# A change to a kernel

A Trainium2 kernel in Tile. Each change is traced through the code before it is run; then its result is given, and at the end why.

## The inputs

From the reference program:

~~~python
kernel_name = 'mk_cond_resid_d1_seqx_r2_c37050'
_drawn_inputs = setup_inputs
def setup_inputs(seed: int=0):
    np.random.seed(seed)
    _w = jnp.asarray
    def _rec_inputs():
        import jax
        import jax.numpy as jnp
        _rk = jax.random.key(seed)
        x = 7.22e-05 + 1 * jax.random.normal(jax.random.fold_in(_rk, 1), (8, 512, 1024), jnp.float32)
        _lenS = 512 - jax.random.randint(jax.random.fold_in(_rk, 7), (8,), 0, max(1, 512 // 4) + 1, jnp.int32)
        _lenS2 = 512 - jax.random.randint(jax.random.fold_in(_rk, 8), (8,), 0, max(1, 512 // 4) + 1, jnp.int32)
        cond_2048 = jax.random.bernoulli(jax.random.fold_in(_rk, 11), 0.5063, (8, 1024)).astype(jnp.float32)
        return (x, cond_2048)
    x, cond_2048 = _rec_inputs()
    def _L0_cond_setup():
        import jax, jax.numpy as jnp
        import numpy as np
        NH = 8
        NEG = -1e+30
        key = jax.random.key(seed)
        k1, k2, k3, k4 = jax.random.split(key, 4)
        B, D, T = (4, 512, 1024)
        x = jax.random.normal(k1, (B, D, T), dtype=jnp.float32)
        mask = jax.random.randint(k2, (B, T), 0, 2).astype(jnp.float32)
        lim = float(np.sqrt(6.0 / (D + D)))
        Wq = jax.random.uniform(k3, (D, D), dtype=jnp.float32, minval=-lim, maxval=lim)
        Wo = jax.random.uniform(k4, (D, D), dtype=jnp.float32, minval=-lim, maxval=lim)
        return {'x': x, 'mask': mask, 'Wq': Wq, 'Wo': Wo}
    _L0_cond_all = _L0_cond_setup()
    _L0_cond_in = {k: v for k, v in _L0_cond_all.items() if k in ('Wq', 'Wo')}
    del _L0_cond_all
    return {'x': x, 'cond_2048': cond_2048, 'L0_cond_Wq': _L0_cond_in['Wq'], 'L0_cond_Wo': _L0_cond_in['Wo']}
def setup_inputs(seed=0):
    import zlib
    import numpy as np
    out = dict(_drawn_inputs(seed))
    spreads = {}
    factors = {}
    for name, (base, spread) in spreads.items():
        noise = np.random.default_rng([zlib.crc32(name.encode()), seed]).standard_normal(out[name].shape)
        drawn = base * np.exp(spread * noise) if base else spread * noise
        out[name] = jnp.asarray(drawn.astype(out[name].dtype))
    for name, factor in factors.items():
        out[name] = (out[name] * factor).astype(out[name].dtype)
    return out
~~~

## The kernel

This version passes the check below. Parts that the changes do not touch are left out, as marked.

~~~python
import math
from collections import defaultdict, deque
from contextlib import ExitStack
import concourse.bass as bass
import concourse.tile as tile
from concourse import mybir
from concourse.masks import make_identity
from concourse._compat import with_exitstack
F32 = mybir.dt.float32
I32 = mybir.dt.int32
AF = mybir.ActivationFunctionType
ALU = mybir.AluOpType
# ... lines 13 to 18 left out
Q = 32
SHORT = 536
LONG = 576
TINY = 1e-26
@with_exitstack
def attention_of_all_tokens(ctx, tc, x, mask, out, ident, wqT, woT):
    nc = tc.nc
    B, D, T = x.shape
    P = 128
    DK = D // NH
    SCALE = 1.0 / math.sqrt(DK)
    ND = D // P
    NT = T // P
# ... lines 32 to 34 left out
    A = P // Q
    sb = ctx.enter_context(tc.tile_pool(name="gsb", bufs=2))
# ... lines 37 to 63 left out
    def prep_tasks(b, pr):
# ... lines 65 to 89 left out
        def values():
# ... lines 91 to 99 left out
        if (b, pr) not in vds:
# ... lines 101 to 108 left out
    es, rs, sums, ris, tes, rbs, cTs, avs = {}, {}, {}, {}, {}, {}, {}, {}
    def scores(u):
        b, pr, h, c = u
# ... lines 112 to 134 left out
        es[u] = e
    def turn(u):
        b, pr, h, c = u
# ... lines 138 to 144 left out
        b, pr, h = head
        nm = "%d_%d_%d" % head
        ri = ris.pop(head)
        pt = bank(f"pr_{nm}")
# ... lines 149 to 159 left out
    def attend(head, part):
        b, pr, h = head
        nm = "%d_%d_%d" % head
# ... lines 163 to 166 left out
        for g in range(part * A // 2, (part + 1) * A // 2):
            for t in range(NT):
                m = t % 2
                for a in range(A):
                    nc.tensor.matmul(
                        av[a][m * DK : (m + 1) * DK, 0 : NT * Q],
                        v4[a * Q : (a + 1) * Q, :, A * t + g],
                        r[a * Q : (a + 1) * Q, A * t + g, :, :].rearrange("p c j -> p (c j)"),
# ... lines 175 to 179 left out
        rows = slice(h * DK, (h + 1) * DK)
        if h == 0:
            tes[b, pr] = [
                sb.tile([P, NT, A, Q], F32, tag=f"te{m}", name=f"te{m}_{nm}", bufs=1)
                for m in range(2)
            ]
            cTs[b, pr] = [
# ... lines 187 to 189 left out
        for a in range(A):
            for m in range(2):
                nc.scalar.copy(
                    te[m][rows, :, a, :],
                    av[a][m * DK : (m + 1) * DK, 0 : NT * Q].rearrange("p (c j) -> p c j", j=Q),
# ... lines 195 to 197 left out
        for n in range(NN):
            cols = slice(n * NB, (n + 1) * NB)
            nc.gpsimd.tensor_tensor(
                flat[0][rows, cols], flat[0][rows, cols], flat[1][rows, cols], ALU.add
            )
            nc.gpsimd.tensor_tensor(
                cTs[b, pr][n][rows, :], flat[0][rows, cols], rbs[b, pr][rows, cols], ALU.mult
            )
        if h == 1 and pr == ND - 1:
            outs.extend(lambda ec=ec, n=n: output(b, ec, n) for n in range(NN) for ec in range(ND))
    def output(b, ec, n):
        nm = f"{b}_{ec}_{n}"
        cols = slice(n * NB, (n + 1) * NB)
        xr = sb.tile([P, NB], F32, tag="xr", name=f"xr_{nm}")
        nc.sync.dma_start(xr, x[b, ec * P : (ec + 1) * P, cols])
        po = bank(f"po_{nm}")
        for dc in range(ND):
            nc.tensor.matmul(
                po,
                woT[:, dc, ec * P : (ec + 1) * P],
                cTs[b, dc][n],
                start=(dc == 0),
                stop=(dc == ND - 1),
            )
        o = sb.tile([P, NB], F32, tag="o", name=f"o_{nm}")
        nc.scalar.copy(o, po)
        nc.gpsimd.tensor_tensor(o, o, xr, ALU.add)
        nc.scalar.dma_start(out[b, ec * P : (ec + 1) * P, cols], o)
    order = [(b, pr) for b in range(B) for pr in range(ND)]
    heads = [(b, pr, h) for b, pr in order for h in range(2)]
    preps, outs = deque(), deque()
    with tc.manual_schedule():
# ... lines 230 to 235 left out
        last = None
        for i in range(len(heads) + 1):
            head = heads[i] if i < len(heads) else None
            before = heads[i - 1] if i else None
            if head:
# ... lines 241 to 245 left out
                elif pr == ND - 2 and b + 1 < B:
                    load_batch(b + 1)
                    load_mask(b + 1)
            for s in range(NT // 2):
                for c in (2 * s, 2 * s + 1):
                    if head:
                        scores((*head, c))
                    if last:
                        turn(last)
                        if last[3] == NT - 1:
                            invert(last[:3])
                    last = (*head, c) if head else None
# ... lines 258 to 270 left out
def attention_of_kept_tokens(ctx, tc, x, mask, wq, wo, out, ident, wqT, woT, verdict, flag):
    nc = tc.nc
    B, D, T = x.shape
    P = 128
    DK = D // NH
    SCALE = 1.0 / math.sqrt(DK)
    ND = D // P
    NT = T // P
    NB = 512
    NN = T // NB
    A = P // Q
    K = D // Q
    NQ = 4
    TA = T // A
    NC = -(-LONG // P)
    LAST = NC - 1
    LP = LAST * P
    W = NC * P
# ... lines 289 to 300 stand in the diff
    ps = ctx.enter_context(tc.tile_pool(name="fps", bufs=2, space=PSUM))
    dr = ctx.enter_context(tc.tile_pool(name="fdr", bufs=2, space=DRAM))
    keep = ctx.enter_context(tc.tile_pool(name="keep", bufs=1))
    within = keep.tile([P, Q], F32, name="within")
    share_of_one = keep.tile([P, 1], F32, name="share_of_one")
    key = keep.tile([P, NC], F32, name="key")
    kept = keep.tile([P, B], F32, name="kept")
    origin = keep.tile([P, NT], I32, name="origin")
    block_origin = keep.tile([P, B, NT], I32, name="block_origin")
    pads = keep.tile([P, B, NC], F32, name="pads")
    pens = keep.tile([P, B, NC], F32, name="pens")
    blanks = keep.tile([P, B, NC], F32, name="blanks")
    low = keep.tile([P, 2, LAST], F32, name="low")
    lowest = keep.tile([P, DK], F32, name="lowest")
    sums = [keep.tile([P, 2, NC], F32, name=f"sums_{i}") for i in range(2)]
    ris = [keep.tile([P, Q], F32, name=f"ris_{i}") for i in range(2)]
    homes = [keep.tile([B * NT, P], F32, name=f"home_{i}") for i in range(2)]
# ... lines 318 to 320 left out
    rows_of_x = [dr.tile([T + 1, D], F32, name=f"xd_{b}", bufs=1) for b in range(B)]
    def banks(name, tag="t"):
        return ps.tile([P, 2, NB], F32, tag=tag, name=name, bufs=2 if tag == "s" else 1)
    def flip(to, block, r):
        nc.tensor.matmul(to, block, ident[heads[r], heads[r]], start=True, stop=True)
    behind = mybir.DependencyInfo(mybir.DependencyClass.Sync, mybir.DependencyReason.DATA)
    reads = {}
    def follow(mm, read):
        if read:
            tc.add_manual_dep(mm.ins, read, behind, reason="other row tiles' banks")
# ... lines 331 to 343 left out
    def load_piece(b, i, queue=None):
        half, a = divmod(i, A)
        if i == 0:
            xs[b] = sb.tile([P, K, TA], F32, tag="x", name=f"x_{b}", bufs=2)
        ks = slice(half * K // 2, (half + 1) * K // 2)
        (queue or nc.sync).dma_start(
            xs[b][a * Q : (a + 1) * Q, ks, :], by_quarters(x[b])[a][:, ks, :]
        )
    def load_natural(b, r, to):
        features = x[b].rearrange("(d p) t -> d p t", d=ND)
        for d in range(ND):
            nc.sync.dma_start(to[:, d, :], features[d][:, r * NB : (r + 1) * NB])
    def turn_first(i, pt, x0):
        r, at = divmod(i * P, NB)
# ... lines 358 to 361 left out
        tag = "oc" if i < 3 else "xin"
        xt = sb.tile([P, D], F32, tag=tag, name=f"xt_0_{i}", bufs=3 if i < 3 else NC)
        nc.scalar.copy(xt, pt[:, i % 2, :])
        nc.gpsimd.dma_start(rows_of_x[0][i * P : (i + 1) * P, :], xt)
    def turn(b, i):
        n = NT // NQ
        xt = sb.tile([P, n, D], F32, tag="xt", name=f"xt_{b}_{i}", bufs=2)
        nc.vector.transpose(
            xt.rearrange("p i (k f) -> p i k f", f=Q),
# ... lines 371 to 377 left out
    def add_features(b, i):
        if i == 0:
            xbars[b] = sb.tile([P, K], F32, tag="xbar", name=f"xbar_{b}")
        ks = slice(i * K // NQ, (i + 1) * K // NQ)
        nc.vector.tensor_reduce(xbars[b][:, ks], xs[b][:, ks, :], axis=AX.X, op=ALU.add)
    def place_ranks(b):
        rank = sb.tile([P, T], F32, tag="rank", name=f"rank_{b}", bufs=1)
        found = sb.tile([P, NC], F32, tag="found", name=f"found_{b}")
        if b:
            source = sb.tile([P, NC], I32, tag="source", name=f"source_{b}")
        else:
            source = keep.tile([P, NC], I32, name="source_0")
# ... lines 390 to 396 left out
    def search(b, i):
        rank, found, source = searches[b]
        junk = sb.tile([P, T], F32, tag="junk", name=f"junk_{b}_{i}", bufs=1)
        col = slice(i, i + 1)
        n = T - i * P
        nc.vector.tensor_scalar(
            junk[:, :n], rank[:, i * P :], key[:, col], 0.0, ALU.is_le, ALU.add, accum_out=found[:, col]
        )
        nc.vector.tensor_scalar(source[:, col], found[:, col], float(i * P), None, ALU.add)
    def gather(b, i):
# ... lines 407 to 409 left out
        xin = sb.tile([P, D], F32, tag="xin", name=f"xin_{b}_{i}", bufs=NC)
# ... lines 411 to 417 left out
    def place_columns(b):
        if b not in xcs:
            xcs[b] = sb.tile([P, ND, NK + 1], F32, tag="xc", name=f"xc_{b}", bufs=2)
        return xcs[b]
    def collect(b, i, pt, at=256):
        n = sizes[i]
        xin, xc = xins[b][i], place_columns(b)
        for d in range(ND):
            for r in range(n // DK):
                for c in range(2):
                    flip(
                        pt[heads[c], r, at + d * DK : at + (d + 1) * DK],
                        xin[heads[r], d * P + c * DK : d * P + (c + 1) * DK],
                        r,
                    )
        def end(copy=nc.vector.tensor_copy):
            if i < LAST:
                copy(
# ... lines 436 to 453 left out
    def put_mean(b, pt, wide):
        xc = place_columns(b)
        at = 384
# ... lines 457 to 466 left out
        def end():
            half = sb.tile([P, ND], F32, tag="half", name=f"half_{b}")
# ... lines 469 to 481 left out
    def project(pair, sweep, read=None):
        b, pr = pair
# ... lines 484 to 503 left out
        copy = nc.scalar.copy(qT[:, :NK].rearrange("p (s k) -> p s k", s=2), pq[:, :, :KH])
# ... lines 505 to 507 left out
        b, pr = pair
# ... lines 509 to 538 left out
    def turn_last_values(pair, pt):
# ... lines 540 to 543 left out
        def end():
            copy = nc.vector.tensor_copy(
# ... lines 546 to 567 left out
        b, pr = pair
# ... lines 569 to 581 left out
        b, pr = pair
# ... lines 583 to 588 left out
    es, rbs, cTs, avs, begun = {}, {}, {}, {}, set()
    def scores(pair, c):
        qT, nm = qTs[pair], "%d_%d_%d" % (*pair, c)
        acc = sums[pair[1] % 2]
        if c < LAST:
            e = sb.tile([P, 2, 2, KH], F32, tag="e", name=f"e_{nm}", bufs=4)
            s = [banks(f"s_{nm}_{h}", "s") for h in range(2)]
            for hf in range(2):
                for h in range(2):
                    for r in range(2):
                        to = slice(r * DK, (r + 1) * DK)
                        at = c * P + r * DK
                        nc.tensor.matmul(
                            s[h][to, hf, :KH],
                            qT[heads[h], at : at + DK],
                            qT[heads[h], hf * KH : (hf + 1) * KH],
# ... lines 605 to 607 left out
            of = [t[:, :, :KH] for t in s]
        else:
            e = sb.tile([P, 2, KH], F32, tag="el", name=f"el_{nm}")
            s = banks(f"s_{nm}", "s")
            for h in range(2):
                for hf in range(2):
                    to = slice(hf * DK, (hf + 1) * DK)
                    nc.tensor.matmul(
                        s[to, h, :KH],
                        qT[heads[h], LP : LP + DK],
                        qT[heads[h], hf * KH : (hf + 1) * KH],
# ... lines 619 to 621 left out
            of = [s[:, h, :KH] for h in range(2)]
        for h in range(2):
# ... lines 624 to 631 left out
            if h == 0:
                reads["scores"] = act.ins.name
        es[pair, c] = e
    def weigh(pair, c, cross, read=None):
        v, e = vs[pair], es[pair, c]
        first = (pair, c) not in begun
        begun.add((pair, c))
        if c == 0 and first:
            avs[pair] = banks("av_%d_%d" % pair, "av")
        for r in range(2):
            rows = slice(r * DK, (r + 1) * DK)
            hf = r ^ cross
            for h in range(2):
                mm = nc.tensor.matmul(
                    avs[pair][heads[h], hf, :KH],
                    v[rows, c, heads[h]],
                    e[rows, h, hf, :] if c < LAST else e[rows, h, :],
                    start=(c == 0 and first),
                    stop=(c == LAST),
                )
                if r == h == 0:
                    follow(mm, read and reads[read])
    def weigh_behind(pair, before, c, read):
        cross = c in (2, 4)
        if c == 0:
            if before:
                weigh(before, LAST - 1, cross, read)
                weigh(before, LAST, cross)
        elif c == 1:
            weigh(pair, 0, cross)
        else:
            weigh(pair, c - 2, cross, read)
            weigh(pair, c - 1, cross)
    def place_contexts(pair):
        cTs[pair] = sb.tile([P, NK], F32, tag="cT", name="cT_%d_%d" % pair, bufs=2 * ND)
        return cTs[pair]
    def by_halves(t):
        return t[:, :NK].rearrange("p (s k) -> p s k", s=2)
    def end_values(pair):
        copy = nc.scalar.copy(by_halves(place_contexts(pair)), avs.pop(pair)[:, :, :KH])
        reads["contexts"] = copy.ins.name
    def end_values_last(pair):
        cT, av = place_contexts(pair), avs.pop(pair)
        for hf in range(2):
            cols = slice(hf * KH, (hf + 1) * KH)
            nc.vector.tensor_tensor(cT[:, cols], av[:, hf, :KH], rbs[pair][:, cols], ALU.mult)
        nc.vector.tensor_copy(cT[:, NK - 1 : NK], qms.pop(pair))
    def spread(pair, inv):
        rb = rbs[pair] = sb.tile([P, W], F32, tag="rb", name="rb_%d_%d" % pair)
        pt = banks("rb_%d" % pair[1])
        for i in range(NC):
            g, at = divmod(i, LAST)
            for h in range(2):
                nc.tensor.matmul(
                    pt[heads[h], g, at * P : (at + 1) * P],
# ... lines 687 to 691 left out
        nc.scalar.copy(rb[:, LP:], pt[:, 1, :P])
        nc.scalar.copy(rb[:, :LP], pt[:, 0, :])
    def inverses(pair):
        b, pr = pair
        acc, ri = sums[pr % 2], ris[pr % 2]
        nc.vector.tensor_tensor(
            acc, acc, shares.pop(pair).unsqueeze(1).to_broadcast([P, 2, NC]), ALU.add
# ... lines 699 to 701 left out
        inv = ri[:, : 2 * NC].rearrange("p (h c) -> p h c", h=2)
# ... lines 703 to 706 left out
    def invert(pair):
        b, pr = pair
        inverses(pair)
        rt = sb.tile([P, Q], F32, tag="rt", name=f"rt_{b}_{pr}")
        nc.vector.transpose(rt, ris[pr % 2])
        row = rows[pair] = dr.tile([2, NC, A, Q], F32, tag="row", name=f"row_{b}_{pr}")
        for a in range(A):
            nc.sync.dma_start(
                row[:, :, a, :].rearrange("h c j -> (h c) j"), rt[a * Q : a * Q + 2 * NC, :]
            )
    def load_inverses(pair):
        row = rows.pop(pair)
        rb = sb.tile([P, W], F32, tag="rb", name="rb_%d_%d" % pair)
        for h in range(2):
            nc.sync.dma_start(
                rb[h * DK : (h + 1) * DK, :],
                row[h].rearrange("c a j -> (c a j)").partition_broadcast(DK),
            )
        rbs[pair] = rb
    def sum_last(pair):
        rb = rbs[pair]
        end = rb[:, LP : LP + DK]
        nc.vector.tensor_tensor(end, end, rb[:, LP + DK : W], ALU.add)
        nc.vector.tensor_tensor(lowest, lowest, end, ALU.min)
        nc.vector.tensor_scalar(end, end, TINY, None, ALU.max)
        nc.vector.reciprocal(end, end)
    def contexts(pair):
        sum_last(pair)
        cT, rb = cTs[pair], rbs.pop(pair)
        nc.vector.tensor_tensor(cT, cT, rb[:, :NK], ALU.mult)
        nc.vector.tensor_copy(cT[:, NK - 1 : NK], qms.pop(pair))
    ods, gs, wholes, pos = {}, {}, {}, {}
    def place_outputs(b):
# ... lines 740 to 823 stand in the diff
        store_result(b, i, oc, nc.sync)
    def load_rows(b, i):
        g = sb.tile([P, D], F32, tag="g", name=f"g_{b}_{i}", bufs=NT)
        nc.sync.dma_start(g, by_tokens(rows_of_x[b][:T, :])[:, i, :])
        gs[b, i] = g
    def finish_blocks(b, i):
        if i == 0:
            wholes[b] = sb.tile([P, K, TA], F32, tag="x", name=f"whole_{b}", bufs=2)
        nc.vector.transpose(
            in_blocks(wholes[b], b)[:, i],
            gs.pop((b, i)).rearrange("p (k f) -> p k f", f=Q),
        )
    def store_whole(b, i, queue=None):
        half, a = divmod(i, A)
        ks = slice(half * K // 2, (half + 1) * K // 2)
        (queue or nc.sync).dma_start(
            by_quarters(out[b])[a][:, ks, :], wholes[b][a * Q : (a + 1) * Q, ks, :]
        )
    def fetch_last(b):
        for i in range(NT):
            tag, bufs = ("xin", NC) if i < NC else ("g", NT)
            g = sb.tile([P, D], F32, tag=tag, name=f"g_{b}_{i}", bufs=bufs)
            most = min(NK, END + (i + 1) * P)
# ... lines 847 to 853 left out
    def fetch(b, i):
        nc.gpsimd.indirect_dma_start(
# ... lines 856 to 859 left out
            compute_op=ALU.add,
        )
    residual = []
    def load_residual(r):
        t = sb.tile([P, ND, NK + 1], F32, tag="xc", name=f"residual_{r}", bufs=2)
        load_natural(B - 1, r, t[:, :, :NB])
        residual.append(t)
    def finish_tokens(b, i):
        r, at = divmod(i * P, NB)
        xr = residual[r][:, :, at : at + P]
        pt = banks(f"o_{b}_{i}", ("t", "av")[i % 2])
# ... lines 871 to 873 left out
        nc.vector.tensor_tensor(xr, o, xr, ALU.add)
# ... lines 875 to 883 left out
    def load_weights(w, nm, queue=None):
        weights[nm] = []
        for e in range(ND):
            t = sb.tile([P, D], F32, tag="g", name=f"{nm}_{e}", bufs=NT)
            (queue or nc.sync).dma_start(t, w[e * P : (e + 1) * P, :])
            weights[nm].append(t)
    def turn_weights(nm, d, pt):
        to = pt[:, d % 2, :]
        for e in range(ND):
            nc.tensor.transpose(
                to[:, e * P : (e + 1) * P], weights[nm][e][:, d * P : (d + 1) * P], ident
            )
        nc.scalar.copy(wqT[:, d, :], to)
    def turn_outputs(d):
        pt = banks(f"wo_t{d}")
        for e in range(ND):
            for r in range(2):
                for c in range(2):
                    at = d * P + c * DK
                    flip(
                        pt[heads[c], r, e * DK : (e + 1) * DK],
                        weights["wo"][e][heads[r], at : at + DK],
                        r,
                    )
        nc.scalar.copy(
            woT[:, d, :].rearrange("p (e r m) -> p r e m", e=ND, r=2),
            pt[:, :, :E].rearrange("p r (e m) -> p r e m", e=ND),
        )
    def early():
        BC = B * NT
# ... lines 914 to 932 left out
        before = keep.tile([BC, B, NT], F32, name="before")
# ... lines 934 to 943 left out
        nc.gpsimd.iota(
            key, pattern=[[P, NC]], base=0, channel_multiplier=1, allow_small_or_imprecise_dtypes=True
# ... lines 946 to 948 left out
        nc.vector.tensor_reduce(
            within, ident.rearrange("p (a f) -> p f a", a=A), axis=AX.X, op=ALU.add
        )
        seen["zero"] = keep.tile([1, D], F32, name="zero")
# ... lines 953 to 958 left out
        nc.vector.tensor_reduce(totals[:, 0:1], mrow, axis=AX.X, op=ALU.add)
        nc.vector.tensor_tensor(odd, mrow, mrow, ALU.mult)
        nc.vector.tensor_tensor(odd, odd, mrow, ALU.not_equal)
        nc.vector.tensor_reduce(totals[:, 1:2], odd, axis=AX.X, op=ALU.add)
        nc.vector.tensor_copy(spread, totals.unsqueeze(2).to_broadcast([BC, 2, P]))
        pt = banks("mcol_t")
        pr = pt[:, 1, :]
        nc.tensor.transpose(pt[:, 0, :BC], mrow, ident[:BC, :BC])
        mcol = keep.tile([P, BC], F32, name="mcol")
        nc.scalar.copy(mcol, pt[:, 0, :BC])
# ... lines 969 to 972 left out
        pk = banks("kept_t", "av")[:, 0, :]
        nc.tensor.matmul(pk[:, 0:B], spread[:, 0, :], same, start=True, stop=True)
        nc.tensor.matmul(pk[:, B : B + 1], spread[:, 1, :], ones[:BC, 0:1], start=True, stop=True)
        rank = keep.tile([BC, P], F32, name="rank_row")
        nc.scalar.copy(rank, pr[:BC, :P])
# ... lines 978 to 982 left out
        pt = banks("rank_t", "s")
# ... lines 984 to 992 left out
        nc.scalar.copy(searches[0][0].rearrange("p (r n) -> p r n", r=NN), pt)
        pt = None
        for i in range(NT):
            if i % 2 == 0:
                pt = banks(f"xt_0_{i}", ("s", "t", "av", "s")[i // 2])
            turn_first(i, pt, x0)
        nc.vector.tensor_scalar(key[DK:P, LAST:NC], key[DK:P, LAST:NC], float(-DK), None, ALU.add)
        nc.vector.tensor_reduce(most[:, 0:1], kept, axis=AX.X, op=ALU.max)
        nc.vector.tensor_tensor(most[:, 0:1], most[:, 0:1], most[:, 1:2], ALU.add)
# ... lines 1002 to 1005 left out
        for i in range(NC):
            search(0, i)
# ... lines 1008 to 1019 left out
        nc.vector.tensor_reduce(xbar, x0, axis=AX.X, op=ALU.add)
        for d in range(ND):
            if d % 2 == 0:
                pt = banks(f"wq_t{d}", ("t", "av")[d // 2])
            turn_weights("wq", d, pt)
    def count_blanks():
        for c in range(LAST):
            nc.vector.tensor_scalar(blanks[:, :, c], kept, -1.0, float(NK), ALU.mult, ALU.add)
        nc.vector.tensor_scalar(
            blanks[:DK, :, LAST], kept[:DK, :], -1.0, float(KH), ALU.mult, ALU.add
        )
        nc.vector.tensor_scalar(blanks[:DK, :, LAST], blanks[:DK, :, LAST], 0.0, None, ALU.max)
        nc.vector.tensor_scalar(
            blanks[DK:P, :, LAST], kept[DK:P, :], -1.0, float(NK), ALU.mult, ALU.add
        )
        nc.vector.tensor_scalar(
            blanks[DK:P, :, LAST], blanks[DK:P, :, LAST], float(KH), None, ALU.min
        )
    def rank_rows():
        BC = B * NT
        rowed = seen["rowed"]
        total = sb.tile([BC, 1], F32, tag="total", name="row_totals", bufs=1)
        nc.vector.tensor_reduce(total, rowed, axis=AX.X, op=ALU.add)
        wide = sb.tile([BC, P], F32, tag="junk", name="row_spread", bufs=1)
        nc.vector.tensor_copy(wide, total.to_broadcast([BC, P]))
        pt = banks("row_t", "av")
        nc.tensor.transpose(pt[:, 0, :BC], rowed, ident[:BC, :BC])
        turned = sb.tile([P, BC], F32, tag="turned", name="row_turned", bufs=1)
        nc.vector.tensor_copy(turned, pt[:, 0, :BC])
        nc.tensor.matmul(pt[:BC, 1, :P], turned, seen["upto"], start=True, stop=False)
# ... lines 1050 to 1056 left out
        rank = seen["rank"] = sb.tile([BC, P], F32, tag="rank_rows", name="rank_rows", bufs=1)
        nc.vector.tensor_copy(rank, pt[:BC, 1, :P])
        nc.sync.dma_start(ranks, rank)
    def place_all():
        mrow, rank = seen["rowed"], seen["rank"]
        home, wrap = homes
        nc.vector.tensor_scalar(home, rank, float(-NK), None, ALU.add)
        nc.vector.tensor_tensor(home, home, mrow, ALU.mult)
        nc.vector.tensor_scalar(home, home, float(NK - 1 + END), None, ALU.add)
        nc.vector.tensor_scalar(wrap, home, float(NK), float(-NK), ALU.is_ge, ALU.mult)
        nc.vector.tensor_tensor(home, home, wrap, ALU.add)
# ... lines 1068 to 1071 left out
            nc.sync.dma_start(placed[:, :B, :], places_of.rearrange("b (p i) -> p b i", i=NT))
            nc.sync.dma_start(placed[:, B, :], places_of[B - 1].rearrange("(c p) -> p c", p=P))
        seen["placed"] = placed
    def turn_places():
        nc.vector.tensor_copy(block_origin, seen["placed"][:, :B, :])
        nc.vector.tensor_copy(origin, seen["placed"][:, B, :])
    def plan():
        todo = defaultdict(list)
        def put(at, task, *args, rank=0):
            todo[at].append((rank, task, args))
        def middle(ahead, take):
            pt = banks("v_%d_%d" % ahead)
            ends = [turn_values(ahead, pt)]
            if take:
                ends.append(collect(*take, pt))
            for end in ends:
                end()
        def alone(take):
# ... lines 1090 to 1155 stand in the diff
                put((b, pr, 0), project, ahead, 0, rank=6)
# ... lines 1157 to 1208 stand in the diff
            for i in range(NT):
# ... lines 1210 to 1216 stand in the diff
        put((last, 1, 3), load_residual, 0, rank=8)
        put((last, 2, 3), load_residual, 1, rank=8)
        put((last, 3, 2), begin_outputs, last, (0, LAST), rank=11)
        put((last, 3, 3), begin_outputs, last, (1, 2), rank=11)
        put((last, 3, 4), begin_outputs, last, (3,), rank=11)
        for d in range(ND):
            put((0, d // 2, 3 + d % 2), turn_outputs, d, rank=12)
        put((0, 1, 1), place_all, rank=1)
        put((0, 1, 3), load_places, rank=1)
        put((0, 2, 1), turn_places, rank=1)
        for b in range(2, B):
            put((0, 2, b % NC), end_rows, b, rank=2)
        return todo
    def late(n):
        fit_to(n)
        for d in (ods, pqs, pos, xcs, es, partials, reads):
            d.clear()
        begun.clear()
        residual.clear()
        for i in range(NC):
            gather(0, i)
        count_blanks()
        for i in range(2 * A):
            load_piece(1, i, nc.gpsimd)
# ... lines 1241 to 1244 left out
        nc.vector.tensor_scalar(xcs[0][:, :, NK], seen["xbar"], 1.0 / T, None, ALU.mult)
        for i in range(NC):
            pt = banks(f"xc_0_{i}", ("av", "t")[i % 2])
            collect(0, i, pt, 0)()
        project_first(pairs[0])
        pt = banks("v_0_0", "s")
        turn_values(pairs[0], pt)()
        square(pairs[0])
        pt = banks("x_0_0", "s")
# ... lines 1254 to 1260 left out
        for p, pair in enumerate(pairs):
# ... lines 1262 to 1265 left out
            for c in range(NC):
# ... lines 1267 to 1272 left out
                scores(pair, c)
                run(0, 1)
                run(5, 10)
                weigh_behind(
                    pair, before, c, "queries" if c == 2 and p and not final else "scores"
# ... lines 1278 to 1294 left out
        last = pairs[-1]
        weigh_behind(None, last, 0, "partials")
        spread(last, inverses(last))
        sum_last(last)
        end_values_last(last)
        po = [banks("po_%d" % i, tag) for i, tag in enumerate(("t", "s", "s"))]
        for j, i in enumerate((0, LAST, *range(1, LAST))):
            end_output(B - 1, i, po[j // 2][:, j % 2, :])
        for i in range(3, NT):
            finish_blocks(B - 2, i)
# ... lines 1305 to 1310 left out
        pt = banks("worst_t", "av")
# ... lines 1312 to 1323 left out
def turn_all_weights(ctx, tc, weights, ident):
    nc = tc.nc
    P, ND, D = weights[0][1].shape
    sb = ctx.enter_context(tc.tile_pool(name="wsb", bufs=2 * ND))
    ps = ctx.enter_context(tc.tile_pool(name="wps", bufs=2, space=PSUM))
    for k, (w, wT) in enumerate(weights):
        rows = []
        for e in range(ND):
            t = sb.tile([P, D], F32, tag="w", name=f"w_{k}_{e}")
            nc.sync.dma_start(t, w[e * P : (e + 1) * P, :])
            rows.append(t)
        for d in range(ND):
            pt = ps.tile([P, D], F32, tag="wt", name=f"wt_{k}_{d}")
# ... lines 1337 to 1340 left out
            nc.scalar.copy(wT[:, d, :], pt)
# ... lines 1342 to 1350 left out
):
    nc = tc.nc
    B, D, T = x.shape
    P = 128
    ND = D // P
    const = ctx.enter_context(tc.tile_pool(name="const", bufs=1))
    ident = const.tile([P, P], F32, name="ident")
    wqT = const.tile([P, ND, D], F32, name="wqT")
    woT = const.tile([P, ND, D], F32, name="woT")
# ... lines 1360 to 1401 left out
~~~

## The check

Each version is built for the chip and then run in the instruction-level simulator with its race detector on. The run must end, and the outputs must be finite and agree with the reference within bounds. A version can fail by a data race, a semaphore race, a deadlock, NaN or inf, wrong values, a read of memory that it has not written, or a refusal by the build. The simulator fills memory that was never written with NaN and refuses most reads of bytes that still belong to an earlier tile. Tile gives a tile its slot at its first write; tiles of one tag take their slots in the order in which the code first writes them, while other ready work may be reordered; a deadlock over slots is found when the kernel is built.

## Change 1, to the kernel above

~~~diff
--- before.py
+++ after.py
@@ -289,12 +289,14 @@
     QW = LP + DK
     E = NB // 2
     assert LP < SHORT < LONG == QW and DK == P // 2 and TA == NT * Q
-    NK = KH = END = 0
+    NK = KH = END = SH = SW = 0
     sizes, places = [], []
     heads = [slice(h * DK, (h + 1) * DK) for h in range(2)]
     def fit_to(n):
-        nonlocal NK, KH, END
+        nonlocal NK, KH, END, SH, SW
         NK, KH, END = n, n // 2, n - LP
+        SH = Q if END <= Q else DK
+        SW = SH * ND
         sizes[:] = [P] * LAST + [DK]
         places[:] = [slice(END + c * P, END + (c + 1) * P) for c in range(LAST)] + [slice(0, END)]
     sb = ctx.enter_context(tc.tile_pool(name="fsb", bufs=2))
@@ -740,84 +742,91 @@
         if b not in ods:
             ods[b] = dr.tile([NK, D], F32, tag="od", name=f"od_{b}")
         return ods[b]
-    def products(po, b, i, chunks, sweep, read=None):
+    def products(po, b, i, sweep, read=None):
         for pr in range(ND):
             for r in range(2):
                 eb = r ^ sweep
                 for c in range(2):
-                    if i < LAST:
-                        to = po[heads[c], eb, :E]
-                        at, es = i * P + c * DK, slice(eb * E, (eb + 1) * E)
-                    else:
-                        to = po[heads[c], eb, E : E + P]
-                        at, es = NK - DK, slice((2 * eb + c) * P, (2 * eb + c + 1) * P)
                     mm = nc.tensor.matmul(
-                        to,
-                        cTs[b, pr][heads[r], at : at + DK],
-                        woT[heads[r], pr, es],
-                        start=(sweep == 0 and pr == 0 and i == chunks[0]),
-                        stop=(sweep == 1 and pr == ND - 1 and i == chunks[-1]),
+                        po[heads[c], eb, :E],
+                        cTs[b, pr][heads[r], i * P + c * DK : i * P + (c + 1) * DK],
+                        woT[heads[r], pr, eb * E : (eb + 1) * E],
+                        start=(sweep == 0 and pr == 0),
+                        stop=(sweep == 1 and pr == ND - 1),
                     )
                     if sweep == 1 and pr == r == c == 0:
                         follow(mm, reads[read])
+    def short_products(po, b, at):
+        for pr in range(ND):
+            for r in range(2):
+                for j in range(P // SH):
+                    nc.tensor.matmul(
+                        po[j * SH : (j + 1) * SH, r, at : at + SW],
+                        cTs[b, pr][heads[r], NK - SH : NK],
+                        woT[heads[r], pr, j * SW : (j + 1) * SW],
+                        start=(pr == 0),
+                        stop=(pr == ND - 1),
+                    )
     def place_result(b, i):
         return sb.tile([P, D], F32, tag="oc", name=f"oc_{b}_{i}", bufs=3)
-    def as_result(oc, i):
-        return oc.rearrange("p (s e) -> p s e", s=2) if i < LAST else (
-            oc[:, :E].rearrange("p (s e) -> p s e", s=2)
-        )
-    def of_banks(po, i):
-        return po[:, :, :E] if i < LAST else po[:, :, E : E + P]
     def store_result(b, i, oc, queue):
         od = place_outputs(b)
         if i < LAST:
             queue.dma_start(od[places[i], :], oc)
             return
-        for c in range(2):
+        for j in range(P // SH):
             queue.dma_start(
-                od[places[i], :].rearrange("t (s c e) -> c t s e", s=2, c=2)[c],
-                as_result(oc, i)[(c + 1) * DK - END : (c + 1) * DK],
-            )
-    def output(b, chunks, sweep, read=None):
+                od[places[i], j * SW : (j + 1) * SW], oc[(j + 1) * SH - END : (j + 1) * SH, :SW]
+            )
+    def output(b, i, sweep, read=None):
         if sweep == 0:
-            pos[b, chunks] = banks("po_%d_%d" % (b, chunks[0]))
-        po = pos[b, chunks]
-        for i in chunks:
-            products(po, b, i, chunks, sweep, read)
+            pos[b, i] = banks("po_%d_%d" % (b, i))
+        products(pos[b, i], b, i, sweep, read)
         if sweep == 0:
             return
-        for i in chunks:
-            oc = place_result(b, i)
-            nc.scalar.copy(as_result(oc, i), of_banks(po, i))
-            store_result(b, i, oc, nc.gpsimd)
+        oc = place_result(b, i)
+        nc.scalar.copy(oc.rearrange("p (s e) -> p s e", s=2), pos.pop((b, i))[:, :, :E])
+        store_result(b, i, oc, nc.gpsimd)
+    def short_output(b, po, at):
+        oc = place_result(b, LAST)
+        half = sb.tile([P, E], F32, tag="short", name=f"short_{b}", bufs=1)
+        nc.vector.tensor_copy(half[:, :SW], po[:, 0, at : at + SW])
+        nc.vector.tensor_tensor(oc[:, :SW], half[:, :SW], po[:, 1, at : at + SW], ALU.add)
+        store_result(b, LAST, oc, nc.gpsimd)
     partials = {}
     def whole_products(po, b, i, first, last):
         for pr in range(first, last):
             if i < LAST:
-                blocks = [(po, cTs[b, pr][:, i * P : (i + 1) * P], woT[:, pr, :])]
+                at, n, w = i * P, P, D
             else:
-                w = woT[:, pr, :].rearrange("p (s c e) -> p c s e", s=2, c=2)
-                blocks = [
-                    (
-                        po[heads[c], :E].rearrange("p (s e) -> p s e", s=2),
-                        cTs[b, pr][:, NK - DK : NK],
-                        w[:, c],
-                    )
-                    for c in range(2)
-                ]
-            for to, left, right in blocks:
-                nc.tensor.matmul(to, left, right, start=(pr == first), stop=(pr == last - 1))
-    def begin_outputs(b, chunks, tag="t"):
-        po = banks("pa_%d_%d" % (b, chunks[0]), tag)
+                at, n, w = NK - SH, SH, SW
+            for j in range(P // n):
+                nc.tensor.matmul(
+                    po[j * n : (j + 1) * n, :w],
+                    cTs[b, pr][:, at : at + n],
+                    woT[:, pr, j * w : (j + 1) * w],
+                    start=(pr == first),
+                    stop=(pr == last - 1),
+                )
+    def whole_output(b, chunks):
+        po = banks("po_%d_%d" % (b, chunks[0]))
         for j, i in enumerate(chunks):
-            n = D if i < LAST else E
+            n = D if i < LAST else SW
+            whole_products(po[:, j, :], b, i, 0, ND)
+            oc = place_result(b, i)
+            nc.scalar.copy(oc[:, :n], po[:, j, :n])
+            store_result(b, i, oc, nc.gpsimd)
+    def begin_outputs(b, chunks):
+        po = banks("pa_%d_%d" % (b, chunks[0]))
+        for j, i in enumerate(chunks):
+            n = D if i < LAST else SW
             whole_products(po[:, j, :], b, i, 0, ND - 1)
             pa = sb.tile([P, D], F32, tag="xin", name=f"pa_{b}_{i}", bufs=NC)
             copy = nc.scalar.copy(pa[:, :n], po[:, j, :n])
             reads["partials"] = copy.ins.name
             partials[i] = pa
     def end_output(b, i, po):
-        n = D if i < LAST else E
+        n = D if i < LAST else SW
         whole_products(po, b, i, ND - 1, ND)
         oc = place_result(b, i)
         nc.vector.tensor_tensor(oc[:, :n], po[:, :n], partials[i][:, :n], ALU.add)
@@ -1090,66 +1099,74 @@
             pt = banks("xc_%d_%d" % take)
             collect(*take, pt)()
         extra = {}
-        def begin_end(ahead, take, mean):
+        def begin_end(ahead, take, mean, short):
             pt = extra[ahead] = banks("x_%d_%d" % ahead, "s")
             ends = [turn_last_values(ahead, pt)]
             if take:
                 ends.append(collect(*take, pt, P))
             if mean:
                 ends.append(put_mean(mean, pt, seen.pop(("wide", mean))))
+            if short is not None:
+                short_products(pt, short, P)
             for end in ends:
                 end()
+            if short is not None:
+                short_output(short, pt, P)
             top_of(ahead)
         def end_end(pair):
             bias_of(pair, extra.pop(pair))
             blank_share(pair)
         def widen(b):
             seen["wide", b] = spread_mean(b)
-        takes, shorts, means = {}, {}, {}
+        takes, lasts, means, shorts = {}, {}, {}, {}
         for n in range(1, B):
             m = n - 2
             if n == 1:
-                loads = None
-                turns = [(0, 0, 1), (0, 0, 2), (0, 0, 3), (0, 1, 0)]
-                finds = [(0, 0, 0), (0, 0, 3), (0, 0, 4), (0, 1, 1), (0, 1, 2)]
-                feats = [(0, 0, 2), (0, 1, 2), (0, 1, 3), (0, 1, 3)]
-                pulls = [(0, 1, 1), (0, 1, 2), (0, 1, 3), (0, 1, 4), (0, 2, 0)]
-                turned = [(0, 2, 2), (0, 2, 3), (0, 2, 3), (0, 2, 4)]
-                shorts[0, 2], means[0, 1] = n, n
+                loads = []
+                turns = [(0, 0, 1), (0, 0, 1), (0, 0, 2), (0, 0, 2)]
+                finds = [(0, 0, 0), (0, 0, 0), (0, 1, 0), (0, 1, 0), (0, 1, 1)]
+                feats = [(0, 1, 1), (0, 1, 1), (0, 1, 2), (0, 1, 2)]
+                pulls = [(0, 1, 0), (0, 1, 1), (0, 1, 2), (0, 1, 3), (0, 1, 4)]
+                turned = [(0, 1, 4), (0, 2, 2), (0, 2, 3), (0, 2, 4)]
+                means[0, 2], lasts[0, 2] = n, (n, LAST)
             elif n == 2:
-                loads = [(0, 1, i // 2) for i in range(8)]
-                turns = [(0, 2, 2), (0, 2, 3), (0, 3, 2), (0, 3, 3)]
-                finds = [(0, 2, 0), (0, 3, 0), (1, 0, 0), (1, 0, 1), (1, 1, 0)]
-                feats = [(0, 3, 0), (0, 3, 1), (0, 3, 3), (1, 0, 3)]
-                pulls = [(1, 0, 0), (1, 0, 1), (1, 0, 3), (1, 1, 0), (1, 1, 1)]
-                turned = [(1, 0, 3), (1, 0, 4), (1, 1, 2), (1, 2, 2)]
+                loads = [(0, 0, 2 + i // 3) for i in range(8)]
+                turns = [(0, 2, 0), (0, 2, 1), (0, 3, 0), (0, 3, 1)]
+                finds = [(0, 2, 1), (0, 3, 0), (0, 3, 1), (1, 0, 0), (1, 1, 0)]
+                feats = [(0, 3, 2), (0, 3, 2), (0, 3, 2), (1, 0, 2)]
+                pulls = [(0, 3, 4), (1, 0, 0), (1, 0, 1), (1, 0, 3), (1, 1, 1)]
+                turned = [(1, 0, 2), (1, 0, 4), (1, 1, 2), (1, 2, 2)]
             else:
                 loads = [(m - 1, 3, i // 2) for i in range(8)]
-                turns = [(m, 0, 2), (m, 0, 3), (m, 1, 2), (m, 1, 3)]
+                turns = [(m, 0, 0), (m, 0, 1), (m, 0, 2), (m, 0, 2)]
                 finds = [(m, 2, 0), (m, 3, 0), (m + 1, 0, 0), (m + 1, 1, 0), (m + 1, 1, 1)]
-                feats = [(m, 0, 3), (m, 1, 3), (m, 2, 3), (m, 2, 3)]
+                feats = [(m, 1, 0), (m, 1, 1), (m, 1, 2), (m, 1, 2)]
                 pulls = [(m, 2, 4), (m, 3, 3), (m + 1, 0, 3), (m + 1, 1, 3), (m + 1, 1, 4)]
                 turned = [(m, 3, 2), (m + 1, 0, 2), (m + 1, 1, 2), (m + 1, 2, 2)]
             if n > 1:
-                shorts[n - 1, 2], means[n - 1, 0] = n, n
+                lasts[n - 1, 2], means[n - 1, 0] = (n, LAST), n
                 put((m, 1, 4), load_ranks, n, rank=2)
-                for i, at in enumerate(loads):
-                    put(at, load_piece, n, i, rank=1)
+            for i, at in enumerate(loads):
+                put(at, load_piece, n, i, rank=1)
             for i, at in enumerate(turns):
-                put(at, turn, n, i, rank=2)
+                put(at, turn, n, i, rank=20)
             for i, at in enumerate(feats):
-                put(at, add_features, n, i, rank=3)
+                put(at, add_features, n, i, rank=21)
             b, pr = [at for at in means if means[at] == n][0]
-            put((b, pr, 3), widen, n, rank=4)
+            put((b, pr, 3), widen, n, rank=19)
             for i in range(NC):
-                put(finds[i], search, n, i, rank=1)
+                put(finds[i], search, n, i, rank=18)
                 put(pulls[i], gather, n, i, rank=2)
                 if i == LAST:
                     continue
-                if turned[i][2] == 2 and turned[i][:2] not in takes:
+                if turned[i][2] == 2:
                     takes[turned[i][:2]] = (n, i)
+                elif turned[i] == (0, 1, 4):
+                    lasts[0, 1] = (n, i)
                 else:
                     put(turned[i], alone, (n, i), rank=12)
+        for b in range(B - 2):
+            shorts[b + 2, 0] = b
         for p, (b, pr) in enumerate(pairs[:-1]):
             ahead = pairs[p + 1]
             if p:
@@ -1157,52 +1174,43 @@
                 put((b, pr, 1), project, ahead, 1, "contexts", rank=11)
             else:
                 put((b, pr, 0), project, ahead, 1, "bias", rank=6)
-            short = shorts.get((b, pr))
             put((b, pr, 2), middle, ahead, takes.get((b, pr)), rank=11)
             put((b, pr, 3), square, ahead, rank=11)
             put(
                 (b, pr, 4),
                 begin_end,
                 ahead,
-                short and (short, LAST),
+                lasts.get((b, pr)),
                 means.get((b, pr)),
+                shorts.get((b, pr)),
                 rank=-2,
             )
             put((b, pr, 4), end_end, ahead, rank=7)
         for b in range(B - 1):
             m = b + 2
-            if b < B - 3:
+            slots = [(m, i // NC, i % NC) for i in range(ND * NC)]
+            if b < B - 2:
                 for i in range(LAST - 1):
-                    put((b + 1, i + 1, 3), output, b, (i,), 0, rank=6)
-                    put((b + 1, i + 1, 4), output, b, (i,), 1, "values", rank=6)
-                put((m, 0, 3), output, b, (LAST - 1, LAST), 0, rank=6)
-                put((m, 0, 4), output, b, (LAST - 1, LAST), 1, "values", rank=6)
-                slots = [(m, i // NC, i % NC) for i in range(2 * NC * 2)]
+                    put((b + 1, i + 1, 3), output, b, i, 0, rank=6)
+                    put((b + 1, i + 1, 4), output, b, i, 1, "values", rank=6)
+                put((m, 0, 3), output, b, LAST - 1, 0, rank=6)
+                put((m, 0, 4), output, b, LAST - 1, 1, "values", rank=6)
                 firsts, fetches = slots[2:10], slots[7:15]
-                ends = [(2, 2), (2, 3), (2, 4), (3, 2), (3, 3), (3, 3), (3, 3), (3, 4)]
+                ends = [(2, 2), (2, 2), (2, 2), (3, 0), (3, 1), (3, 2), (3, 2), (3, 2)]
+                if b == B - 3:
+                    fetches = [slots[7 + i // 2] for i in range(NT)]
+                    ends = [(1, 4), (2, 0), (2, 0), (2, 1), (2, 1), (2, 2), (2, 2), (2, 3)]
                 ends = [(m, *at) for at in ends]
-                sends = [(m + 1, i // NC, i % NC) for i in range(8)]
-            elif b == B - 3:
-                for i in range(2):
-                    put((b + 1, i + 1, 3), output, b, (i,), 0, rank=6)
-                    put((b + 1, i + 1, 4), output, b, (i,), 1, "values", rank=6)
-                put((b + 1, 3, 3), output, b, (2,), 0, rank=-1)
-                put((b + 1, 3, 3), output, b, (2,), 1, "scores", rank=15)
-                put((b + 1, 3, 4), output, b, (LAST - 1, LAST), 0, rank=-1)
-                put((b + 1, 3, 4), output, b, (LAST - 1, LAST), 1, "scores", rank=15)
-                firsts = [(6, 3, 1), (6, 3, 2), (6, 3, 3), (6, 3, 4)]
-                firsts += [(7, 0, 0), (7, 0, 0), (7, 0, 1), (7, 0, 1)]
-                fetches = [(7, 0, 1 + i // 2) for i in range(NT)]
-                ends = [(7, 0, 3), (7, 0, 4), (7, 1, 0), (7, 1, 0)]
-                ends += [(7, 1, 1), (7, 1, 2), (7, 1, 2), (7, 1, 3)]
-                sends = [(7, 1, 4)] + [(7, 2, i // 2) for i in range(7)]
+                if b < B - 3:
+                    sends = [(m + 1, i // NC, i % NC) for i in range(8)]
+                else:
+                    sends = [(m, 2, 4)] + [(m, 3, i // 2) for i in range(7)]
             else:
                 for i, at in enumerate([(7, 1, 3), (7, 1, 4), (7, 2, 3), (7, 2, 4)]):
                     chunks = (i,) if i < LAST - 1 else (LAST - 1, LAST)
-                    put(at, output, b, chunks, 0, rank=-1)
-                    put(at, output, b, chunks, 1, "scores", rank=15)
-                slots = [(7, i // NC, i % NC) for i in range(2 * NC * 2)]
-                firsts = slots[7:15]
+                    put(at, whole_output, b, chunks, rank=11)
+                firsts = [(7, 2, 0), (7, 2, 1), (7, 2, 2), (7, 2, 2), (7, 2, 3), (7, 2, 3)]
+                firsts += [(7, 2, 4), (7, 2, 4)]
                 fetches = [(7, 3, 1 + i // 2) for i in range(NT)]
                 ends = [(7, 3, 3), (7, 3, 4), (7, 3, 4)]
                 sends = []
@@ -1210,7 +1218,7 @@
                 put(firsts[i], load_rows, b, i, rank=1)
                 put(fetches[i], fetch, b, i, rank=3)
             for i, at in enumerate(ends):
-                put(at, finish_blocks, b, i, rank=1.5)
+                put(at, finish_blocks, b, i, rank=22)
             for i, at in enumerate(sends):
                 put(at, store_whole, b, i, rank=4)
         last = B - 1
~~~

### Trace

**Step 1. The hunks, in order.**
- `fit_to`: adds `SH` and `SW`, and sets them with `NK, KH, END`.
- Output helpers: `products` loses the short chunk. `short_products` and `short_output` are new (tag `short`, one buffer, [128, 256] F32). `store_result` stores `P // SH` pieces. `whole_products` is rewritten and `whole_output` is new, on PSUM tag `t`.
- `begin_end`: gains `short`, placed at columns 128 and up of the `s` tile.
- Tables: new times for loads, turns, finds, feats, pulls and turned, with ranks 18 to 22. `lasts` and `shorts` are separated.
- Output plan: b=5 joins the regular path, b=6 uses `whole_output`, and new times touch tags `g`, `x`, `od`, `oc`.

**Step 2. Shapes of the short chunk.** `NC`=5, `LAST`=4, `LP`=512. For NK=536, END=24, SH=32, SW=128. For NK=576, END=64, SH=64, SW=256. Then `P // SH` × SW = 4×128 or 2×256, both 512 features. The left operand `NK - SH : NK` is 504..536 or 512..576. The store takes rows `(j+1)*SH-END` to `(j+1)*SH`: for j=0 rows 8..32 or 0..64, which are tokens 512 to NK. The destination `places[LAST]` is 0..END and columns `j*SW`. Every element is named once. Is `SH` zero when used? `late` calls `fit_to(n)` first, and `plan` touches SH only inside closures.

**Step 3. PSUM bits in `short_products`.** Output is `po[j*SH:(j+1)*SH, r, 128:128+SW]`. At SH=32 each j is one quadrant, at SH=64 two. `start=(pr == 0)` clears bank r on those quadrants only, and for each (r, j) the first write is pr=0 and the rest accumulate. No other matmul is issued between them. The earlier flips in the bank lose bits but not data, so their later reads stay right. The two row halves fall in two banks, and `short_output` adds them: `half` from bank 0, then `half` plus bank 1, one PSUM input per Vector instruction, as the Trainium skill's PSUM page requires.

**Step 4. Does anything share columns 128..384?** `shorts` is at (2..7, 0). `lasts` is at (0,1), (0,2) and (n-1, 2), so never pr=0 of b≥2. `put_mean` starts at 384, and 128+256=384. At (0,2), collect of the last chunk uses 128..384 of bank 0 and the mean starts at 384. At (0,1), collect of chunk 0 uses both banks at 128..384, with no mean. Disjoint throughout.

**Step 5. Row tiles in one bank.** The PSUM page forbids two row tiles writing one bank at once. `flip` in `collect` uses bank r with rows `heads[r]`; `short_products` uses bank r with `heads[r]` too. The insides of `turn_last_values` and `put_mean` are left out, so their banks cannot be checked. What of `bias_of` afterwards, which takes the same tile? A matmul into a bank that Vector reads is ordered behind `short_output`, which waits for the products. `whole_output` uses all 128 rows in a fresh tile throughout.

**Step 6. Tag `t`, one buffer, across two steps.** `output(..., 0)` at step 3 rank 6 holds it until step 4 rank 6. Who first writes a `t` tile in between? `alone` stands at (0,2,3), (0,2,4), (1,0,4); outputs begin at (1,1,3) and (2,0,3). `begin_end` uses `s`. `middle` is at step 2. `whole_output` at (7,1,3), (7,1,4), (7,2,3), (7,2,4) completes within itself, after (7,0,4). `widen` moved from rank 4 to 19 at (2,0,3), behind the held tile; `spread_mean` is left out, so whether it takes a bank is unseen.

**Step 7. `follow` for b=5.** Sweep 1 at (6,1..3,4) and (7,0,4) uses `reads["values"]`. `begin_end` at rank -2 exists for every pair but (7,3), and the existing batches use the same placement. The line recording the key is left out.

**Step 8. Contexts and `od`.** `cT` has 8 buffers. (2,0)'s context is first written during (2,1), while batch 0's last reads are at (2,0,4). Batch 6 is read until (7,2,4), and batches 6 and 7 together fill the eight. od_6 is first written at (7,1,3), and od_4's fetches ended at (6,2,4).

**Step 9. Input pipeline.** n=1: turns end (0,0,2), first gather (0,1,0). Searches 0,1 at (0,0,0), 2,3 at (0,1,0), 4 at (0,1,1); gathers at (0,1,0..4), each after its search. Collects at (0,1,4), (0,2,2), (0,2,3), (0,2,4), (0,2,4), before project at (0,3,0). n=2: search 3 (1,0,0), gather (1,0,3), collect (1,2,2); search 4 (1,1,0), gather (1,1,1). n=3: search 4 (2,1,1), gather (2,1,4), collect (2,2,4). Features end before `widen` each time: (0,1,2)/(0,2,3), (1,0,2)/(1,0,3), (1,1,2)/(2,0,3). `xin` with five: xin_2_0 at (0,3,4) replaces xin_1_0 collected (0,1,4); xin_3_4 at (2,1,4) replaces xin_2_4 collected (1,2,4). `rank`, one buffer: rank_2 at (0,1,4) after search (0,1,1); rank_4 at (2,1,4) after (2,1,1).

**Step 10. Tag `x`, two buffers.** x_3 (0,3,0) follows x_1's last read (0,1,2). x_4 (1,3,0) follows x_2's (1,0,2). whole_0 (2,2,2) follows x_3's (1,1,2). whole_5 (7,1,4) follows whole_3's stores in (6,0..1). whole_6 (7,3,3) follows whole_4's stores ending (7,1,2). No wait turns back on itself.

**Step 11. Tag `g`, eight buffers, tight at the end.** g_6_0 (7,2,0) needs g_5_0, finished (7,1,4). g_6_1 (7,2,1) needs finish (7,2,0). g_6_3 (7,2,2) needs (7,2,1). g_6_5 (7,2,3) needs (7,2,2). g_6_7 (7,2,4) needs (7,2,3). Each is one step later. b=5 fetches (7,1,2)..(7,2,0) precede their finishes; stores begin (7,2,4) after the last finish (7,2,3).

**Step 12. Ranks 18 to 22.** Visible calls are `run(0, 1)` and `run(5, 10)`; the others are left out, so whether the last range reaches 22 is unseen. The old highest rank was 15.

**Step 13. Space.** Growth is one 1 KiB tile per partition; the total cannot be formed. PSUM stays at 2+2+4 banks.

**Step 14. Weighing.** No printed line yields a fault. The riskiest new access is the short chunk in the `s` tile, closed by `start=(pr == 0)` per quadrant, by bank r for `heads[r]`, and by columns ending at 384. The remaining doubt is in unseen lines: `put_mean`, `spread_mean` and the upper `run` range. The forecast is that it passes.

Verdict before the run: it passes the check (chance of passing: 77 in 100).

### Result

The version passed the check. It also gave the right result on a Trainium2 chip.

## Why change 1 passed

A near version read memory that it had not written, or went out of bounds:

~~~text
RuntimeError: Attempt to read data for psum tensor x_2_1_2923 (id: 146) accessed memory that's potentially conflicting with
  - s_2_0_3_0_2876 (line 325, id: 143)
~~~

From that version to this one:

~~~diff
--- before.py
+++ after.py
@@ -757,10 +757,10 @@
                     if sweep == 1 and pr == r == c == 0:
                         follow(mm, reads[read])
-    def short_products(po, b):
+    def short_products(po, b, at):
         for pr in range(ND):
             for r in range(2):
                 for j in range(P // SH):
                     nc.tensor.matmul(
-                        po[j * SH : (j + 1) * SH, r, :SW],
+                        po[j * SH : (j + 1) * SH, r, at : at + SW],
                         cTs[b, pr][heads[r], NK - SH : NK],
                         woT[heads[r], pr, j * SW : (j + 1) * SW],
@@ -788,5 +788,5 @@
         nc.scalar.copy(oc.rearrange("p (s e) -> p s e", s=2), pos.pop((b, i))[:, :, :E])
         store_result(b, i, oc, nc.gpsimd)
-    def short_output(b, po, at=0):
+    def short_output(b, po, at):
         oc = place_result(b, LAST)
         half = sb.tile([P, E], F32, tag="short", name=f"short_{b}", bufs=1)
@@ -1108,5 +1108,5 @@
                 ends.append(put_mean(mean, pt, seen.pop(("wide", mean))))
             if short is not None:
-                short_products(pt, short)
+                short_products(pt, short, P)
             for end in ends:
                 end()
~~~

The delicate access is the short last chunk, which borrows part of the `s`-tagged tile that `begin_end` takes. `short_output(short, pt, P)` reads `po[:, 0, at : at + SW]` and `po[:, 1, at : at + SW]` from column 128. This is safe because `short_products(pt, short, P)` writes the same range, `at : at + SW`, in both banks and on all 128 partitions.

In the near version the products went to `:SW`, with `SW` 128 or 256, while the read still began at 128. Columns 128 to 255 (`SW` 128) or 256 to 383 (`SW` 256) then had no write from the products. The message names `x_2_1`, the tile made at step (2, 0, 4), where `shorts[2, 0]` is 0 and `lasts` has no entry, so no `collect` fills the range. The bytes still belonged to `s_2_0_3_0`, the scores tile earlier in the same tag. The reader is likely the `tensor_copy` into `half`, the first to touch the range; the message gives no instruction.

The range also ends at 384 at most, where `put_mean` starts with `at = 384`. The rule that a read may not touch an earlier tile's bytes comes from the simulator's check and its message.

The trace in hindsight. The forecast was right. Steps 2 to 4 decided it: they give the widths, place the short products at columns 128 and up and end the range at 384 at most, clear of the mean. Step 4 has the placements right: `shorts` at (2..7, 0), `lasts` at (0,1), (0,2) and (n-1, 2). The matching offset of writer and reader, the point of the near version, was only implied. Steps 5, 6, 7 and 12 left doubts on unprinted lines: `turn_last_values` and `put_mean`, the banks of `spread_mean`, the recorded `"values"` key, and whether `run` reaches rank 22. The pass settles them for this check, and the correct chip result agrees for that run.

To carry over. When a small result is packed into a free column range of a shared PSUM tile, check that the matmuls and the evacuating reads use the same offset and width, at a step where no other task fills that range, and that the range ends before its neighbour starts.
